# A change to a kernel

A Trainium2 kernel in raw Bass. Each change is traced through the code before it is run; then its result is given, and at the end why.

## The inputs

From the reference program:

~~~python
kernel_name = 'mk_perceiver_d1_seqx_r4_c825d0'
~~~

The reference program's inputs, by name, type and shape:

~~~text
x: float32 [32, 32, 1024]
ctx_4096: float32 [32, 257, 1024]
L0_xattn_Wq: float32 [1024, 1024]
L0_xattn_Wk: float32 [1024, 256]
L0_xattn_Wv: float32 [1024, 256]
L0_xattn_Wo: float32 [1024, 1024]
L0_attn_eta: float32 [1]
L0_ffn_gate_w: float32 [1024, 8]
L0_ffn_expert_w: float32 [8, 1024, 1024]
~~~

## The kernel

This version passes the check below. Parts that the changes do not touch are left out, as marked.

~~~python
from contextlib import ExitStack
import concourse.bass as bass
from concourse import mybir
ALU = mybir.AluOpType
ACT = mybir.ActivationFunctionType
AXX = mybir.AxisListType.X
F32 = mybir.dt.float32
F32R = mybir.dt.float32r
U32 = mybir.dt.uint32
I32 = mybir.dt.int32
P = 128
B = 32
SQ = 32
SK = 257
D = 1024
# ... lines 16 to 19 left out
NT = B * SQ // P
# ... lines 21 to 23 left out
E = 8
SKP = SK + 1
PASSES = ((0, 0), (0, 1), (1, 0))
SLOT = KC * D
SLOT_BYTES = 4 * SLOT
HIGH0, HIGH1, LOW0, LOW1, STAGE = (i * SLOT_BYTES for i in range(5))
class Shared:
    def __init__(self, nc, ctx):
        sb = lambda *a: ctx.enter_context(nc.sbuf_tensor(*a))
        sem = lambda n: ctx.enter_context(nc.semaphore(n))
# ... lines 34 to 42 left out
        self.banks = [ctx.enter_context(nc.psum_tensor(f"bank{i}", [P, 512], F32)) for i in range(8)]
        self.chunk_loaded = [sem(f"chunk_loaded{c}") for c in range(KC)]
        self.cx_loaded = [sem("cx_loaded0"), sem("cx_loaded1")]
def wait_apart(eng, sem, value, passed):
    eng.wait_ge(sem, value)
    if not known(value):
        eng.sem_inc(passed, 1)
def known(t):
    return isinstance(t, int)
class LayerNorm:
# ... lines 53 to 63 left out
        par = t % 2
# ... lines 65 to 70 left out
    def normalize(self, dve, t, out, src):
        par = t % 2
        dve.wait_ge(self.rstd_ready, t + 1)
        return dve.tensor_scalar(out, src, self.mean_var[:, par, 0:1], self.rstd[:, par:par + 1], ALU.subtract, ALU.mult)
# ... lines 75 to 77 left out
    def on_gpsimd(self, pool, t):
        par = t % 2
        pool.wait_ge(self.var_ready, t + 1)
        pool.tensor_scalar(self.var_eps[:, par:par + 1], self.mean_var[:, par, 1:2], EPS, None, ALU.add).then_inc(self.eps_added, 1)
# ... lines 82 to 92 left out
def slot_cols(s):
    return slice(s * DH, (s + 1) * DH)
TURNED_BY_SCALAR = (1, 4, 7)
def attend(nc, sh, x, wq, wk, wv, wo, context, q_dram, k_dram, vlast_dram):
    with ExitStack() as ctx:
        sb = lambda *a: ctx.enter_context(nc.sbuf_tensor(*a))
        sem = lambda n: ctx.enter_context(nc.semaphore(n))
# ... lines 100 to 286 left out
        def _(act):
# ... lines 288 to 304 left out
            def q_high(g, *units):
                if g >= 2:
                    act.wait_ge(q_stored[g % 2], 32 * (g // 2))
                for u in units:
                    act.wait_ge(q_done, UNITS * g + u + 1)
                    act.activation(qs[g % 2][0][:, :, 2 * u:2 * u + 2, :].rearrange("p b m q -> p m b q"),
                                   q_ps(UNITS * g + u)[:, :].rearrange("p (m b q) -> p m b q", m=2, q=SQ), ACT.Copy, scale=SCALE).then_inc(q_h_ready, 1)
# ... lines 312 to 350 left out
            for b in range(STEPS):
                project, next_one, heads, rest = stage(b)
                par = b % 2
                for s in range(NG):
# ... lines 355 to 358 left out
                    if heads:
                        act.wait_ge(max_done, NG * (b - 1) + s + 1)
                        act.activation(prob[:, 1 - par, s, 0:SK], s_ps[s % 2][:, 0:SK], ACT.Exp, bias=nmax[:, 1 - par, s:s + 1],
# ... lines 362 to 369 left out
                    if i in TURNED_BY_SCALAR and (rest if s < 2 else heads):
# ... lines 371 to 373 left out
                    if s == 3 and rest:
# ... lines 375 to 388 left out
        def _(dve):
# ... lines 390 to 396 left out
            def x_low(t):
                g = t // 2
                for h in range(2):
                    dve.wait_ge(xT_h_ready, 2 * t + h + 1)
                    rows = (slice(None), slice(4 * h, 4 * h + 4), slice(t % 2 * P, (t % 2 + 1) * P))
# ... lines 402 to 411 left out
            def q_low(g, *units):
                if g >= 2:
                    dve.wait_ge(q_stored[g % 2], 32 * (g // 2))
                for u in units:
                    dve.wait_ge(q_h_ready, UNITS * g + u + 1)
                    for m in range(2):
                        dve.scalar_tensor_tensor(out=qs[g % 2][1][:, :, 2 * u + m, :],
                                                 in0=q_ps(UNITS * g + u)[:, m * GT:(m + 1) * GT].rearrange("p (b q) -> p b q", q=SQ),
                                                 scalar=SCALE, in1=qs[g % 2][0][:, :, 2 * u + m, :].bitcast(F32),
                                                 op0=ALU.mult, op1=ALU.subtract).then_inc(q_l_ready, 1)
# ... lines 422 to 478 left out
            def normalize(a, i):
# ... lines 480 to 482 left out
                dve.tensor_scalar(prob[:, a % 2, i, 0:SK], prob[:, a % 2, i, 0:SK], rsums[:, i:i + 1], None, ALU.mult).then_inc(prob_ready, 1)
            for b in range(STEPS):
                project, next_one, heads, rest = stage(b)
                par = b % 2
                for s in range(NG):
# ... lines 488 to 494 left out
                    if s == 0 and rest:
# ... lines 496 to 506 left out
                    if i not in TURNED_BY_SCALAR and (rest if s < 2 else heads):
# ... lines 508 to 516 left out
        def _(pe):
# ... lines 518 to 574 left out
            def project(b, s, first):
                if s < 2 and b < B:
                    keys(b, s + 2, first)
                elif 2 <= s < 6 and b < B:
# ... lines 579 to 581 left out
                elif s >= 6 and b + 1 < B:
# ... lines 583 to 655 left out
            for b in range(STEPS):
                project_on, next_one, heads, rest = stage(b)
                for s in range(NG):
# ... lines 659 to 667 left out
                    if s == 2 and rest:
# ... lines 669 to 671 left out
                    if s < 2 and rest:
# ... lines 673 to 680 left out
MT = 2 * NT + E - 2
AHEAD = 3
COLS = MT + AHEAD
ROWS = (E - 1) * B * SQ + (COLS - E + 2) * P
FIXED = 3
HEAD = 2
HIGH_PASSES, LOW_PASS = (0, 2), 1
EARLY = NT - 3
NEVER = 1e6
GW = SQ + E
def finish(nc, sh, x, eta, gate, expert_w, out, n_dram, slot_dram):
    with ExitStack() as ctx:
        work = nc.sbuf_base - sh.base
        assert work == STAGE + 16 * D
        ctx.enter_context(nc.sbuf_tensor("work", [P, 6 * D], F32))
        sb = lambda *a: ctx.enter_context(nc.sbuf_tensor(*a))
        sem = lambda n: ctx.enter_context(nc.semaphore(n))
        ident, banks, oT, wo_s, w, chunk_loaded = sh.ident, sh.banks, sh.oT, sh.wo, sh.w, sh.chunk_loaded
        x_in, acc = sh.at("x_in2", STAGE, [P, 2, D]), sh.at("acc", STAGE, [P, 2, D])
        x2, y, x3, n = (sh.at(name, STAGE + 8 * D * (i + 1), [P, 2, D]) for i, name in enumerate(("x2", "y", "x3", "n")))
        raw = sh.at("raw", STAGE + 8 * D, [P, KC, D])
        first_raw = [sh.at("expert0_raw", LOW0, [P, KC, D]), sh.at("expert1_raw", LOW1, [P, KC, D])]
        rows = [sb("rows_h", [P, 2, D], F32R), sb("rows_l", [P, 2, D], F32R)]
        ot = [part[:, :, :].rearrange("p a (c n) -> p a c n", n=P) for part in rows]
# ... lines 705 to 712 stand in the diff
        var_eps2, var_eps3 = sb("var_eps2", [P, 1], F32), sb("var_eps3", [P, 1], F32)
        rstd2, rstd3 = sb("rstd2", [P, 1], F32), sb("rstd3", [P, 1], F32)
        shift3 = sb("shift3", [P, 1], F32)
        minus_half = sb("minus_half", [P, 1], F32)
        std_plus_one = sb("std_plus_one", [P, 2, 1], F32)
        gated = sb("gated", [P, 2, E], F32)
        scaled_gated = sb("scaled_gated", [P, 2, E], F32)
        low = sb("low", [P, 1], F32)
        prob = sb("prob2", [P, SQ], F32)
        psum_row = sb("psum_row", [P, 1], F32)
        scale = sb("scale", [P, 2, 1], F32)
        probT = sb("probT", [P, P], F32)
# ... lines 725 to 733 left out
        before = sb("before", [P, E], F32)
        short = sb("short", [1, FIXED], F32)
# ... lines 736 to 738 left out
        slot = sb("slot", [P, 2 * NT], I32)
# ... lines 740 to 743 left out
        entries = sb("entries", [P, 4 * NT], I32)
        no_tokens = sb("no_tokens", [P, 2 * ROWS // P], I32)
# ... lines 746 to 750 left out
        zero8 = sb("zero8", [P, E], F32)
        tile_iota = sb("tile_iota", [1, COLS], F32)
        reached = sb("reached", [1, COLS, E], F32)
        start = sb("start", [1, COLS, E], F32)
        expert, opened, number, place, splits, only = (sb(name, [1, COLS], F32) for name in ("expert", "opened", "number", "place", "splits", "only"))
        o_ps, t_ps, r_ps, g_ps, e_ps = banks[0:2], banks[2:4], banks[4:6], banks[6], banks[7]
        y_ps = [banks[0:2], banks[4:6]]
        mix_cols, rank_cols, count_cols = slice(0, E), slice(64, 64 + E), slice(128, 128 + E)
        x_loaded = [sem("x2_loaded0"), sem("x2_loaded1")]
        small_loaded, slots_cleared, consts = sem("small_loaded"), sem("slots_cleared"), sem("consts")
        ot_h_ready, ot_l_ready, xo_done = sem("ot_h_ready"), sem("ot_l_ready"), sem("xo_done")
        x2_ready, stats2_ready, var2_ready, eps2_added, rstd2_ready, std_ready, y_ready, u_ready = (
            sem("x2_ready"), sem("stats2_ready"), sem("var2_ready"), sem("eps2_added"), sem("rstd2_ready"),
            sem("std_ready"), sem("y_ready"), sem("u_ready"))
        t_done, t_copied, g_done, gated_ready, low_ready, prob_ready, probT_ready = (
            sem("t_done"), sem("t_copied"), sem("g_done"), sem("gated_ready"), sem("low_ready"), sem("prob_ready"), sem("probT_ready"))
        psr_ready, scale_ready, r_done, mix_done, x3_ready = (
            sem("psr_ready"), sem("scale_ready"), sem("r_done"), sem("mix_done"), sem("x3_ready"))
        stats3_ready, var3_ready, eps3_added, rstd3_ready, shift3_ready, n_ready = (
            sem("stats3_ready"), sem("var3_ready"), sem("eps3_added"), sem("rstd3_ready"), sem("shift3_ready"), sem("n_ready"))
        x3_stored = [sem("x3_stored0"), sem("x3_stored1")]
        route, gap_ready, egap_ready, both_ready, rank_done, rows_ready = (
            sem("route"), sem("gap_ready"), sem("egap_ready"), sem("both_ready"), sem("rank_done"), sem("rows_ready"))
        early_counted, shortage, padded = sem("early_counted"), sem("shortage"), sem("padded")
# ... lines 775 to 785 stand in the diff
            return eng.value_load(tiles[0:1, what, bass.ds(i - FIXED, 1)], min_val=0, max_val=most)
# ... lines 787 to 804 stand in the diff
        block = ctx.enter_context(nc.Block(no_gpsimd_drain=True))
        @block.sync
        def _(sp):
            def load_x(t):
                sp.dma_start(x_in[:, t % 2, :], x[t * P:(t + 1) * P, :]).then_inc(x_loaded[t % 2], 16)
            def load_first(e, c):
                sp.dma_start(first_raw[e][:, c, :], expert_w[e, c * P:(c + 1) * P, :]).then_inc(chunk_loaded[c], 16)
            def store(t):
                sp.wait_ge(x3_ready, 2 * t + 2)
                sp.dma_start(out[t * P:(t + 1) * P, :], x3[:, t % 2, :]).then_inc(x3_stored[t % 2], 16)
                sp.wait_ge(n_ready, t + 1)
                sp.dma_start(n_dram[t * P:(t + 1) * P, :], n[:, t % 2, :]).then_inc(x3_stored[t % 2], 16)
            load_x(0)
            load_x(1)
            for b in range(BT):
                sp.dma_start(yT[:, :, b, SQ:GW], gate.rearrange("(c p) e -> p c e", p=P)).then_inc(small_loaded, 16)
            sp.dma_start(eta_sb[:, :], eta.rearrange("(a b) -> a b", a=1).to_broadcast([P, 1])).then_inc(small_loaded, 16)
            sp.wait_ge(consts, 12)
            sp.dma_start(slot_dram.rearrange("(p n) o -> p (n o)", p=P), no_tokens[:, :]).then_inc(slots_cleared, 16)
            for c in range(KC):
                load_first(0, c)
            for t in range(NT + 2):
                if 1 <= t < NT - 1:
                    sp.wait_ge(x2_ready, 2 * t)
                    load_x(t + 1)
                if t == EARLY + 2:
# ... lines 831 to 837 stand in the diff
                        load_first(1, c)
                if on(t, 2):
                    store(t - 2)
# ... lines 841 to 856 stand in the diff
                for c in range(KC):
                    sp.wait_ge(w_l_ready, KC * e - KC + c + 1)
                    load_chunk(e, c)
        @block.gpsimd
        def _(pool):
            pool.memset(probT[:, :], 0.0).then_inc(consts, 1)
            pool.memset(ones[:, :], 1.0).then_inc(consts, 1)
            pool.memset(before[:, :], 0.0).then_inc(consts, 1)
            pool.iota(no_tokens[:, :], [[1, 2 * ROWS // P]], base=B * SQ, channel_multiplier=2 * ROWS // P).then_inc(consts, 1)
            pool.memset(zero8[:, :], 0.0).then_inc(consts, 1)
            pool.iota(expert_iota[:, :], [[1, E]], base=0, channel_multiplier=0, allow_small_or_imprecise_dtypes=True).then_inc(consts, 1)
            pool.iota(region[:, :], [[B * SQ, E]], base=0, channel_multiplier=0, allow_small_or_imprecise_dtypes=True).then_inc(consts, 1)
            pool.iota(entries[:, :].rearrange("p (t k c) -> p t k c", k=2, c=2)[:, :, :, 0], [[P, NT], [0, 2]], base=0,
                      channel_multiplier=1).then_inc(consts, 1)
            pool.iota(steps128[:, :, :], [[0, E], [P, NT]], base=0, channel_multiplier=0, allow_small_or_imprecise_dtypes=True).then_inc(consts, 1)
            pool.iota(tile_iota[:, :], [[1, COLS]], base=0, channel_multiplier=0, allow_small_or_imprecise_dtypes=True).then_inc(consts, 1)
            pool.memset(only[:, :], 0.0).then_inc(consts, 1)
            pool.memset(minus_half[:, :], -0.5).then_inc(consts, 1)
            pool.wait_ge(consts, 12)
            pool.affine_select(out=earlier[:, :], in_=ones[:, :], compare_op=ALU.is_gt, fill=0.0, base=0,
                               pattern=[[1, P]], channel_multiplier=-1).then_inc(consts, 1)
            pool.memset(steps128[:, 1:E, 0:1], -1.0).then_inc(consts, 1)
            pool.memset(steps128[:, 0, 0:2], NEVER).then_inc(consts, 1)
            pool.memset(steps128[:, 1, 1:2], NEVER).then_inc(consts, 1)
            pool.wait_ge(slots_cleared, 16)
            def norm_y(t):
                pool.wait_ge(var2_ready, t + 1)
                pool.tensor_scalar(var_eps2[:, :], mean_var2[:, 1:2], EPS, None, ALU.add).then_inc(eps2_added, 1)
                pool.wait_ge(eps2_added, t + 1)
                pool.tensor_tensor(rstd2[:, :], var_eps2[:, :], minus_half[:, :], ALU.pow).then_inc(rstd2_ready, 1)
            def deviation(t):
# ... lines 888 to 890 left out
                pool.tensor_scalar(std_plus_one[:, t % 2, :], var_eps2[:, :], rstd2[:, 0:1], 1.0, ALU.mult, ALU.add).then_inc(std_ready, 1)
            def add_y(t):
# ... lines 893 to 895 left out
                for h in range(2):
                    cols = slice(h * 512, (h + 1) * 512)
                    pool.tensor_tensor(x3[:, t % 2, cols], x2[:, t % 2, cols], y[:, t % 2, cols], ALU.add).then_inc(u_ready, 1)
            def norm_n(t):
                pool.wait_ge(var3_ready, t + 1)
                pool.tensor_scalar(var_eps3[:, :], mean_var3[:, 1:2], EPS, None, ALU.add).then_inc(eps3_added, 1)
                pool.wait_ge(eps3_added, t + 1)
                if t >= 1:
                    pool.wait_ge(n_ready, t)
                    pool.wait_ge(egap_ready, t)
                pool.tensor_tensor(rstd3[:, :], var_eps3[:, :], minus_half[:, :], ALU.pow).then_inc(rstd3_ready, 1)
                pool.wait_ge(rstd3_ready, t + 1)
                pool.tensor_scalar(shift3[:, :], mean_var3[:, 0:1], rstd3[:, 0:1], -1.0, ALU.mult, ALU.mult).then_inc(shift3_ready, 1)
            def scatter_slots(t):
                pool.wait_ge(rows_ready, t + 1)
                for c in range(2):
                    pool.indirect_dma_start(slot_dram, bass.IndirectOffsetOnAxis(ap=slot[:, 2 * t + c:2 * t + c + 1], axis=0),
                                            entries[:, 4 * t + 2 * c:4 * t + 2 * c + 2], None).then_inc(scattered, 16)
            def first_row(i):
# ... lines 915 to 949 stand in the diff
                    deviation(t - 1)
                    add_y(t - 1)
                if on(t, 2):
                    norm_n(t - 2)
                    if t == EARLY + 2:
                        for par in range(2):
# ... lines 956 to 1014 stand in the diff
        def _(act):
            def ot_high(t):
                if t >= 2:
                    act.wait_ge(xo_done, 2 * t - 2)
                act.activation(ot[0][:, t % 2, :, :], oT[:, t, :, :], ACT.Copy).then_inc(ot_h_ready, 1)
            def copy_y(t):
                if t >= 1:
                    act.wait_ge(g_done, t)
                for h in range(2):
                    act.wait_ge(t_done, 2 * t + h + 1)
                    act.activation(yT[:, 4 * h:4 * h + 4, :, 0:SQ], t_ps[h][:, :].rearrange("p (k b q) -> p k b q", k=4, q=SQ),
                                   ACT.Copy).then_inc(t_copied, 1)
            def exp_gap(t):
                act.wait_ge(gap_ready, t + 1)
                act.wait_ge(rstd3_ready, t + 1)
                act.activation(egap[:, :], gap[:, :], ACT.Exp, scale=rstd3[:, 0:1]).then_inc(egap_ready, 1)
            def normalize_n(t):
# ... lines 1032 to 1034 left out
                act.activation(n[:, t % 2, :], x3[:, t % 2, :], ACT.Identity, bias=shift3[:, 0:1], scale=rstd3[:, 0:1]).then_inc(n_ready, 1)
            def shares(t):
                act.wait_ge(low_ready, t + 1)
                act.activation(prob[:, :], g_ps[:, 0:SQ], ACT.Exp, bias=low[:, 0:1], scale=-1.0,
                               accum_out=psum_row[:, :]).then_inc(prob_ready, 1)
            def first_high(e, *chunks):
                for c in chunks:
                    if e == 0:
                        act.wait_ge(ot_l_ready, c + 1)
                    else:
                        act.wait_ge(xo_done, 2 * NT)
                    act.wait_ge(chunk_loaded[c], 48 + 16 * e)
                    act.activation(w[0][:, e * SLOT + c * D:e * SLOT + (c + 1) * D], first_raw[e][:, c, :], ACT.Copy).then_inc(w_h_ready, 1)
            def rows_high(i, par):
                if known(i) and i < 2:
                    act.wait_ge(xo_done, 2 * NT - 2 + 2 * i)
                else:
                    act.wait_ge(y_done, 2 * i - 2)
# ... lines 1053 to 1058 stand in the diff
                    ot_high(t + 1)
                if 1 <= t < NT:
                    first_high(0, t - 1)
                if t == NT - 1:
                    first_high(0, NT - 1)
                if t == NT:
                    rows_high(0, 0)
                if on(t, 1):
                    copy_y(t - 1)
                if on(t, 2):
                    exp_gap(t - 2)
                    normalize_n(t - 2)
                if on(t, 1):
                    shares(t - 1)
# ... lines 1073 to 1095 stand in the diff
            def ot_low(t):
                dve.wait_ge(ot_h_ready, t + 1)
                dve.tensor_tensor(ot[1][:, t % 2, :, :], oT[:, t, :, :], ot[0][:, t % 2, :, :].bitcast(F32), ALU.subtract).then_inc(ot_l_ready, 1)
            def add_x(t, h):
                par = t % 2
                cols = slice(h * 512, (h + 1) * 512)
                dve.wait_ge(x_loaded[par], 16 * (t // 2) + 16)
                if t >= 2:
                    dve.wait_ge(u_ready, 2 * t - 2)
                dve.wait_ge(xo_done, 2 * t + h + 1)
                dve.tensor_tensor(x2[:, par, cols], o_ps[h][:, :], x_in[:, par, cols], ALU.add).then_inc(x2_ready, 1)
            def moments(t):
                par = t % 2
                for h in range(2):
                    dve.wait_ge(x2_ready, 2 * t + h + 1)
# ... lines 1111 to 1115 left out
            def normalize_y(t):
                par = t % 2
                dve.wait_ge(rstd2_ready, t + 1)
                dve.tensor_scalar(y[:, par, :], x2[:, par, :], mean_var2[:, 0:1], rstd2[:, 0:1], ALU.subtract, ALU.mult).then_inc(y_ready, 1)
            def add_mixed(t):
                par = t % 2
                dve.wait_ge(scale_ready, t + 1)
                for h in range(2):
                    cols = slice(h * 512, (h + 1) * 512)
                    dve.wait_ge(u_ready, 2 * t + h + 1)
                    dve.wait_ge(r_done, 2 * t + h + 1)
                    dve.scalar_tensor_tensor(out=x3[:, par, cols], in0=r_ps[h][:, :], scalar=scale[:, par, :],
                                             in1=x3[:, par, cols], op0=ALU.mult, op1=ALU.add).then_inc(x3_ready, 1)
# ... lines 1129 to 1140 left out
            def route_tile(t):
# ... lines 1142 to 1144 left out
                chain(dve.scalar_tensor_tensor(out=logits[:, :], in0=e_ps[:, mix_cols], scalar=scale[:, par, :],
                                               in1=scaled_gated[:, par, :], op0=ALU.mult, op1=ALU.add))
# ... lines 1147 to 1154 left out
                dve.tensor_tensor(both[:, :], hot[:, 0, :], hot[:, 1, :], ALU.add).then_inc(both_ready, 1)
            def rank_tile(t):
                dve.wait_ge(egap_ready, t + 1)
                chain(dve.tensor_scalar(denom[:, :], egap[:, :], 1.0, None, ALU.add))
                weight = [entries[:, 4 * t + 2 * k + 1:4 * t + 2 * k + 2].bitcast(F32) for k in range(2)]
                chain(dve.reciprocal(weight[0], denom[:, :]))
                dve.tensor_tensor(weight[1], egap[:, :], weight[0], ALU.mult)
                dve.wait_ge(rank_done, t + 1)
                chain(dve.tensor_tensor(ranked[:, :], e_ps[:, rank_cols], region[:, :], ALU.add))
                dve.tensor_tensor(before[:, :], before[:, :], both[:, :], ALU.add)
                chain(dve.tensor_tensor(row[:, :, :], hot[:, :, :], ranked[:, :].unsqueeze(1).to_broadcast([P, 2, E]), ALU.mult))
                chain(dve.tensor_reduce(slot_f[:, :], row[:, :, :], AXX, ALU.add))
                chain(dve.tensor_copy(slot[:, 2 * t:2 * t + 2], slot_f[:, :]))
                dve.sem_inc(rows_ready, 1)
            def turn_shares(t):
                par = t % 2
                if t == 0:
                    dve.wait_ge(consts, 16)
# ... lines 1173 to 1178 left out
                for b in range(BT):
                    q = slice(b * SQ, (b + 1) * SQ)
                    o = dve.transpose(probT[q, q], prob[q, :])
                o.then_inc(probT_ready, 1)
                dve.tensor_tensor(gated[:, par, :], g_ps[:, SQ:GW], zero8[:, :], ALU.add).then_inc(gated_ready, 1)
                dve.wait_ge(std_ready, t + 1)
                dve.tensor_tensor(scaled_gated[:, par, :], g_ps[:, SQ:GW], std_plus_one[:, par, :].to_broadcast([P, E]),
                                  ALU.mult).then_inc(gated_ready, 1)
                dve.reciprocal(scale[:, par, :], psum_row[:, :]).then_inc(psr_ready, 1)
                dve.wait_ge(psr_ready, t + 1)
                dve.tensor_tensor(scale[:, par, :], scale[:, par, :], eta_sb[:, :], ALU.mult).then_inc(scale_ready, 1)
            def first_low(e, *chunks):
                for c in chunks:
                    high, rest = (part[:, e * SLOT + c * D:e * SLOT + (c + 1) * D] for part in w)
                    dve.wait_ge(w_h_ready, KC * e + c + 1)
                    dve.tensor_tensor(rest, first_raw[e][:, c, :], high.bitcast(F32), ALU.subtract).then_inc(w_l_ready, 1)
            def pad_first_tiles():
                dve.wait_ge(early_counted, 1)
                dve.tensor_scalar(short[:, :], e_ps[0:1, count_cols][:, 0:FIXED], -1.0, float(P), ALU.mult, ALU.add).then_inc(shortage, 1)
                dve.wait_ge(shortage, 1)
                dve.scalar_tensor_tensor(out=before[0:1, 0:FIXED], in0=short[:, :], scalar=0.0, in1=before[0:1, 0:FIXED],
                                         op0=ALU.max, op1=ALU.add).then_inc(padded, 1)
                dve.wait_ge(padded, 1)
            def rows_low(i, par):
                for h in range(2):
# ... lines 1204 to 1216 stand in the diff
                    add_x(t - 1, 1)
                    moments(t - 1)
                    if t == EARLY + 2:
                        pad_first_tiles()
                    if t == NT:
                        rows_low(0, 0)
                    normalize_y(t - 1)
                if on(t, 2):
                    add_mixed(t - 2)
                    route_tile(t - 2)
                if t + 1 < NT:
                    ot_low(t + 1)
# ... lines 1229 to 1232 left out
                if on(t, 2) and t < NT:
                    rank_tile(t - 2)
                if t == NT - 1:
                    first_low(0, NT - 1)
                if on(t, 1):
                    turn_shares(t - 1)
                if t == NT:
                    first_low(1, 0)
                if t >= NT:
                    rank_tile(t - 2)
                if t == NT:
                    first_low(1, 1)
# ... lines 1245 to 1251 stand in the diff
                    o.then_inc(plan, 1)
                done[0] += len(together)
                dve.wait_ge(plan, done[0])
            dve.wait_ge(counted, 1)
            then(dve.tensor_tensor(over[:, :, :], e_ps[:, count_cols].unsqueeze(2).to_broadcast([P, E, NT]), steps128[:, :, :], ALU.is_gt))
            then(dve.tensor_reduce(n_tiles[:, :], over[:, :, :], AXX, ALU.add))
            then(dve.tensor_tensor_scan(first[:, :], n_tiles[:, :], zero8[:, :], 0.0, ALU.add, ALU.add))
            last = first[0:1, E - 1:E]
            then(dve.tensor_tensor(begin[:, :], first[:, :], n_tiles[:, :], ALU.subtract),
                 dve.tensor_tensor(tiles[:, 3, :], tile_iota[:, :], last.to_broadcast([1, COLS]), ALU.is_lt),
                 dve.tensor_copy(tiles[:, 4, 0:1], last))
            begin_b = begin[0:1, :].unsqueeze(1).to_broadcast([1, COLS, E])
            then(dve.tensor_tensor(reached[:, :, :], tile_iota[:, :].unsqueeze(2).to_broadcast([1, COLS, E]), begin_b, ALU.is_ge))
            then(dve.tensor_tensor(start[:, :, :], reached[:, :, :], begin_b, ALU.mult),
                 dve.tensor_reduce(expert[:, :], reached[:, :, :], AXX, ALU.add))
            then(dve.tensor_reduce(opened[:, :], start[:, :, :], AXX, ALU.max),
                 dve.tensor_scalar(tiles[:, 0, :], expert[:, :], -1.0, None, ALU.add),
                 dve.tensor_scalar(splits[:, :], expert[:, :], float(E), None, ALU.is_lt),
                 dve.tensor_tensor(only[:, 0:COLS - 1], expert[:, 1:COLS], expert[:, 0:COLS - 1], ALU.is_gt))
            then(dve.tensor_tensor(number[:, :], tile_iota[:, :], opened[:, :], ALU.subtract),
                 dve.scalar_tensor_tensor(out=splits[:, :], in0=expert[:, :], scalar=1.0, in1=splits[:, :], op0=ALU.is_gt, op1=ALU.mult))
            then(dve.scalar_tensor_tensor(out=place[:, :], in0=expert[:, :], scalar=2.5, in1=number[:, :], op0=ALU.is_lt, op1=ALU.add),
# ... lines 1274 to 1307 stand in the diff
            def product(t, unit):
                h = unit // 4
                if unit == 0:
                    pe.wait_ge(ot_l_ready, t + 1)
                if unit % 4 == 0 and t >= 1:
                    pe.wait_ge(x2_ready, 2 * t - 1 + h)
                for k in range(unit % 4 * 2, unit % 4 * 2 + 2):
                    for m, (a, b) in enumerate(PASSES):
                        o = pe.matmul(o_ps[h][:, :], ot[a][:, t % 2, k, :], wo_s[b][:, k, h * 512:(h + 1) * 512],
                                      start=(k == 0 and m == 0), stop=(k == KC - 1 and m == 2))
                if unit % 4 == 3:
                    o.then_inc(xo_done, 1)
# ... lines 1320 to 1339 left out
            def mix(t):
                if t == 0:
                    pe.wait_ge(consts, 16)
# ... lines 1343 to 1349 left out
                if t == EARLY:
# ... lines 1351 to 1360 left out
            def turn_rows(i, par):
                pe.wait_ge(xg_loaded, 16 * HEAD if known(i) and i < HEAD else 16 * i + 16)
                for k in range(KC):
                    if k % 4 == 0:
                        if known(i) and i == 0:
# ... lines 1366 to 1368 left out
                        if known(i) and i == 1:
                            pe.wait_ge(t_copied, 2 * NT - 1 + k // 4)
                    o = pe.transpose(t_ps[k // 4][:, k % 4 * P:(k % 4 + 1) * P], xg[:, par, k * P:(k + 1) * P], ident[:, :])
                    if k % 4 == 3:
                        o.then_inc(gT_done, 1)
            def fixed_products(i, h, passes, chunks):
                for k in chunks:
                    for m in passes:
                        a, b = PASSES[m]
                        o = pe.matmul(y_ps[i % 2][h][:, :], gT[a][:, i % 2, k * P:(k + 1) * P],
# ... lines 1379 to 1381 left out
            def first_tile(*chunks):
                for k in chunks:
                    if k == 0:
                        pe.wait_ge(gT_l_ready, 2)
                        pe.wait_ge(x2_ready, 2 * NT)
                    pe.wait_ge(w_l_ready, k + 1)
                    for h in range(2):
                        o = fixed_products(0, h, range(3), [k])
                        if k == KC - 1:
                            o.then_inc(y_done, 1)
            def second_tile():
# ... lines 1393 to 1398 left out
                for h in range(2):
# ... lines 1400 to 1404 left out
                    o.then_inc(y_done, 1)
            def third_tile():
                pe.wait_ge(gT_l_ready, 6)
                pe.wait_ge(acc_ready, 2)
                for h in range(2):
                    if h == 1:
                        turn_rows(3, 1)
                    fixed_products(2, h, range(3), range(KC)).then_inc(y_done, 1)
            for t in range(NT):
                for unit in range(KC):
                    if unit == 1 and t == EARLY + 2:
                        count(EARLY, early_counted)
# ... lines 1417 to 1427 left out
            first_tile(0)
            turn_y(NT - 1)
            first_tile(1)
            products_of_rows(NT - 1)
            first_tile(2)
            rank(NT - 2)
            mix(NT - 1)
            first_tile(3, 4)
            rank(NT - 1)
            first_tile(5)
            count(NT, counted)
            first_tile(6, 7)
# ... lines 1440 to 1446 stand in the diff
                pe.wait_ge(gT_l_ready, 2 * i + 2)
                pe.wait_ge(acc_ready, 2 * i - 2)
                for unit in range(KC):
                    h = unit // 4
                    if unit == 4:
                        turn_rows(i + 1, 1 - par)
                    for k in range(unit % 4 * 2, unit % 4 * 2 + 2):
                        for m, (a, b) in enumerate(PASSES):
                            o = pe.matmul(y_ps[par][h][:, :], gT[a][:, par, k * P:(k + 1) * P],
                                          w[b][:, bass.ds(slot_at + (k * D + h * 512), 512)],
                                          start=(k == 0 and m == 0), stop=(k == KC - 1 and m == 2))
                    if unit % 4 == 3:
                        o.then_inc(y_done, 1)
            planned_tiles(pe, step)
def program(nc, x, context, wq, wk, wv, wo, eta, gate, expert_w, out):
    scratch = lambda name, shape, dt: nc.dram_tensor(name, shape, dt, kind="Internal").ap()
# ... lines 1463 to 1465 left out
    n_dram = scratch("n_scratch", [B * SQ, D], F32)
    slot_dram = scratch("slot_scratch", [ROWS, 2], I32)
    with ExitStack() as ctx:
        sh = Shared(nc, ctx)
        attend(nc, sh, x, wq, wk, wv, wo, context, q_dram, k_dram, vlast_dram)
        finish(nc, sh, x, eta, gate, expert_w, out, n_dram, slot_dram)
# ... lines 1472 to 1494 left out
~~~

## The check

Each version is built for the chip and then run in the instruction-level simulator with its race detector on. The run must end, and the outputs must be finite and agree with the reference within bounds. A version can fail by a data race, a semaphore race, a deadlock, NaN or inf, wrong values, a read of memory that it has not written, or a refusal by the build. The simulator fills memory that was never written with NaN and refuses most reads of bytes that still belong to an earlier tile.

## Change 1, to the kernel above

~~~diff
--- before.py
+++ after.py
@@ -705,8 +705,8 @@
         gT = rows
         xg = sb("xg", [P, 2, D], F32)
         yT = sb("yT", [P, KC, BT, GW], F32)
-        tiles = sb("tiles", [1, 11, COLS], I32)
-        idx, idx_out = sb("idx", [P, 2, 2], I32), sb("idx_out", [P, 2, 2], I32)
+        tiles = sb("tiles", [1, 9, COLS], I32)
+        idx = sb("idx", [P, 4, 2], I32)
         eta_sb = sb("eta_sb", [P, 1], F32)
         stats2, stats3 = sb("stats2", [P, 2, 6], F32), sb("stats3", [P, 2, 6], F32)
         mean_var2, mean_var3 = sb("mean_var2", [P, 2], F32), sb("mean_var3", [P, 2], F32)
@@ -775,11 +775,11 @@
         scattered, counted, plan = sem("scattered"), sem("counted"), sem("plan")
         w_h_ready, w_l_ready = sem("w_h_ready"), sem("w_l_ready")
         gT_done, gT_h_ready, gT_l_ready = sem("gT_done"), sem("gT_h_ready"), sem("gT_l_ready")
-        fixed_idx_loaded, last_idx_loaded, last_idx_out_loaded = sem("fixed_idx_loaded"), sem("last_idx_loaded"), sem("last_idx_out_loaded")
-        idx_loaded, idx_out_loaded, xg_loaded, acc_loaded = sem("idx_loaded"), sem("idx_out_loaded"), sem("xg_loaded"), sem("acc_loaded")
+        fixed_idx_loaded, last_idx_loaded = sem("fixed_idx_loaded"), sem("last_idx_loaded")
+        idx_loaded, xg_loaded = sem("idx_loaded"), sem("xg_loaded")
         y_done, acc_ready, passed = sem("y_done"), sem("acc_ready"), sem("passed")
         written = [sem("written0"), sem("written1")]
-        PLANNED = 33
+        PLANNED = 27
         def on(t, lag):
             return 0 <= t - lag < NT
         def entry(eng, i, what, most):
@@ -787,18 +787,19 @@
         def planned_tiles(eng, step):
             last = FIXED + MT
             group = 4
-            def from_tile(i, parity, left):
+            assert FIXED == 3
+            def from_tile(i, place, left):
                 with eng.If(entry(eng, i, 3, 1) > 0):
-                    step(i, parity)
+                    step(i, place)
                     if left > 1:
-                        from_tile(i + 1, 1 - parity, left - 1)
+                        from_tile(i + 1, (place + 1) % 4, left - 1)
             eng.wait_ge(plan, PLANNED)
-            step(FIXED, FIXED % 2)
+            step(FIXED, FIXED)
             with eng.Fori(0, (last - FIXED - 1) // group) as several:
-                from_tile(group * several + FIXED + 1, (FIXED + 1) % 2, group)
+                from_tile(group * several + FIXED + 1, (FIXED + 1) % 4, group)
             rest = (last - FIXED - 1) % group
             if rest:
-                from_tile(last - rest, (last - rest) % 2, rest)
+                from_tile(last - rest, (last - rest) % 4, rest)
         def fixed_rows(i):
             row = (0, B * SQ, P)[i]
             return slot_dram[row:row + P, :]
@@ -831,7 +832,6 @@
                     sp.wait_ge(scattered, 32 * EARLY)
                     for i in range(HEAD):
                         sp.dma_start(idx[:, i, :], fixed_rows(i)).then_inc(fixed_idx_loaded, 16)
-                        sp.dma_start(idx_out[:, i, :], fixed_rows(i)).then_inc(fixed_idx_loaded, 16)
                 if t == NT:
                     sp.wait_ge(xo_done, 2 * NT)
                     for c in range(KC):
@@ -841,16 +841,13 @@
             def load_chunk(e, c):
                 sp.dma_start(raw[:, c, :], expert_w[bass.ds(e, 1), c * P:(c + 1) * P, :].rearrange("o p n -> p (o n)")).then_inc(chunk_loaded[c], 16)
             sp.wait_ge(scattered, 32 * NT)
-            sp.wait_ge(xg_loaded, 16 * HEAD)
-            sp.dma_start(idx[:, 0, :], fixed_rows(2)).then_inc(last_idx_loaded, 16)
+            sp.dma_start(idx[:, 2, :], fixed_rows(2)).then_inc(last_idx_loaded, 16)
             sp.wait_ge(u_ready, 2 * NT)
             sp.wait_ge(x3_ready, 2 * NT)
             for par in range(2):
                 sp.wait_ge(x3_stored[par], 32 * NT // 2)
             for c in range(4):
                 load_chunk(2, c)
-            sp.wait_ge(written[0], 16)
-            sp.dma_start(idx_out[:, 0, :], fixed_rows(2)).then_inc(last_idx_out_loaded, 16)
             for c in range(4, KC):
                 load_chunk(2, c)
             with sp.Fori(3, E) as e:
@@ -915,35 +912,25 @@
                 e = entry(pool, i, 0, E - 1)
                 j = entry(pool, i, 1, COLS - E + 1)
                 return pool.snap(e * (B * SQ) + j * P, min_val=0, max_val=ROWS - P)
-            def load_idx(dst, i, par):
-                return pool.dma_start(dst[:, par, :], slot_dram[bass.ds(first_row(i), P), :])
+            def load_idx(i, place):
+                return pool.dma_start(idx[:, place, :], slot_dram[bass.ds(first_row(i), P), :])
             def tokens_of(i):
                 return EARLY * P if known(i) and i < HEAD else B * SQ
-            def gather(i, par):
+            def gather(i, place):
                 if known(i) and i < HEAD:
-                    pool.wait_ge(fixed_idx_loaded, 32 * HEAD)
+                    pool.wait_ge(fixed_idx_loaded, 16 * HEAD)
                 elif known(i) and i < FIXED:
                     pool.wait_ge(last_idx_loaded, 16)
                 else:
                     wait_apart(pool, idx_loaded, 16 * i - 16 * (FIXED - 1), passed)
                 tokens = tokens_of(i)
-                pool.indirect_dma_start(xg[:, par, :], None, n_dram[0:tokens, :], bass.IndirectOffsetOnAxis(ap=idx[:, par, 0:1], axis=0),
+                pool.indirect_dma_start(xg[:, place % 2, :], None, n_dram[0:tokens, :], bass.IndirectOffsetOnAxis(ap=idx[:, place, 0:1], axis=0),
                                         bounds_check=tokens - 1, oob_is_err=False).then_inc(xg_loaded, 16)
-            def gather_out(i, par):
-                if known(i) and i < HEAD:
-                    pool.wait_ge(fixed_idx_loaded, 32 * HEAD)
-                elif known(i) and i < FIXED:
-                    pool.wait_ge(last_idx_out_loaded, 16)
-                else:
-                    wait_apart(pool, idx_out_loaded, 16 * i - 16 * (FIXED - 1), passed)
-                tokens = tokens_of(i)
-                pool.indirect_dma_start(acc[:, par, :], None, out[0:tokens, :], bass.IndirectOffsetOnAxis(ap=idx_out[:, par, 0:1], axis=0),
-                                        bounds_check=tokens - 1, oob_is_err=False).then_inc(acc_loaded, 16)
-            def scatter(i, par):
+            def scatter(i, place):
                 wait_apart(pool, acc_ready, 2 * i + 2, passed)
                 tokens = tokens_of(i)
-                pool.indirect_dma_start(out[0:tokens, :], bass.IndirectOffsetOnAxis(ap=idx_out[:, par, 0:1], axis=0), acc[:, par, :], None,
-                                        bounds_check=tokens - 1, oob_is_err=False).then_inc(written[par], 16)
+                pool.indirect_dma_start(out[0:tokens, :], bass.IndirectOffsetOnAxis(ap=idx[:, place, 0:1], axis=0), acc[:, place % 2, :], None,
+                                        bounds_check=tokens - 1, oob_is_err=False, compute_op=ALU.add).then_inc(written[place % 2], 16)
             for t in range(NT + 2):
                 if on(t, 1):
                     norm_y(t - 1)
@@ -956,59 +943,40 @@
                             pool.wait_ge(x3_stored[par], 32 * ((EARLY + 1 - par) // 2))
                         for i in range(HEAD):
                             gather(i, i)
-                    if t == EARLY + 3:
-                        pool.wait_ge(x2_ready, 2 * NT - 2)
-                        gather_out(0, 0)
                     scatter_slots(t - 2)
-            scatter(0, 0)
             for par in range(2):
                 pool.wait_ge(x3_stored[par], 32 * NT // 2)
             pool.wait_ge(xg_loaded, 16 * HEAD)
             pool.wait_ge(gT_done, 2)
-            gather(2, 0)
-            pool.wait_ge(x2_ready, 2 * NT)
-            pool.wait_ge(written[0], 16)
-            gather_out(1, 1)
+            gather(2, 2)
+            scatter(0, 0)
             pool.wait_ge(plan, PLANNED)
-            load_idx(idx, 3, 1).then_inc(idx_loaded, 16)
+            load_idx(3, 3).then_inc(idx_loaded, 16)
             pool.wait_ge(xg_loaded, 48)
             pool.wait_ge(gT_done, 4)
-            gather(3, 1)
-            load_idx(idx, 4, 0).then_inc(idx_loaded, 16)
+            gather(3, 3)
+            pool.wait_ge(written[0], 16)
+            load_idx(4, 0).then_inc(idx_loaded, 16)
             scatter(1, 1)
-            pool.wait_ge(written[1], 16)
-            gather_out(2, 0)
-            load_idx(idx_out, 3, 1).then_inc(idx_out_loaded, 16)
             pool.wait_ge(xg_loaded, 64)
             pool.wait_ge(gT_done, 6)
             gather(4, 0)
-            load_idx(idx, 5, 1).then_inc(idx_loaded, 16)
-            def others(i):
-                return [pool.value_load(tiles[0:1, 7 + p, bass.ds(i - FIXED, 1)], min_val=16, max_val=16 * MT) for p in range(2)]
-            other_experts = others(FIXED)
-            scatter(2, 0)
-            for p in range(2):
-                wait_apart(pool, written[p], other_experts[p], passed)
-            gather_out(FIXED, FIXED % 2)
-            def step(i, par):
+            pool.wait_ge(written[1], 16)
+            load_idx(5, 1).then_inc(idx_loaded, 16)
+            scatter(2, 2)
+            def step(i, place):
+                par = place % 2
                 pool.wait_ge(gT_done, 2 * i + 2)
                 wait_apart(pool, xg_loaded, 16 * i + 32, passed)
-                gather(i + 2, par)
+                gather(i + 2, (place + 2) % 4)
                 wait_apart(pool, written[1 - par], 8 * (i + par), passed)
-                load_idx(idx_out, i + 1, 1 - par).then_inc(idx_out_loaded, 16)
-                load_idx(idx, i + 3, 1 - par).then_inc(idx_loaded, 16)
-                other_experts = others(i + 1)
-                scatter(i, par)
-                for p in range(2):
-                    wait_apart(pool, written[p], other_experts[p], passed)
-                gather_out(i + 1, 1 - par)
+                load_idx(i + 3, (place + 3) % 4).then_inc(idx_loaded, 16)
+                scatter(i, place)
             used = pool.value_load(tiles[0:1, 4, 0:1], min_val=E - 1, max_val=MT)
-            every_scatter = [pool.value_load(tiles[0:1, 9 + p, 0:1], min_val=16, max_val=16 * MT) for p in range(2)]
+            every_scatter = [pool.value_load(tiles[0:1, 7 + p, 0:1], min_val=16, max_val=16 * MT) for p in range(2)]
             planned_tiles(pool, step)
             pool.wait_ge(idx_loaded, used * 16 + 16 * 3)
-            pool.wait_ge(idx_out_loaded, used * 16 + 16)
             pool.wait_ge(xg_loaded, used * 16 + 16 * (FIXED + 2))
-            pool.wait_ge(acc_loaded, used * 16 + 16 * (FIXED + 1))
             for p in range(2):
                 pool.wait_ge(written[p], every_scatter[p])
         @block.scalar
@@ -1053,6 +1021,15 @@
                 for h in range(2):
                     act.wait_ge(gT_done, 2 * i + h + 1)
                     act.activation(gT[0][:, par, h * 512:(h + 1) * 512], t_ps[h][:, :], ACT.Copy).then_inc(gT_h_ready, 1)
+            def scale_rows(i, place, h):
+                if known(i) and i < 2:
+                    act.wait_ge(consts, 16)
+                    act.wait_ge(x2_ready, 2 * NT - 2 + 2 * i)
+                else:
+                    act.wait_ge(written[place % 2], 8 * (i - place % 2))
+                act.wait_ge(y_done, 2 * i + h + 1)
+                act.activation(acc[:, place % 2, h * 512:(h + 1) * 512], y_ps[place % 2][h][:, :], ACT.Identity, bias=zero8[:, 0:1],
+                               scale=idx[:, place, 1:2].bitcast(F32)).then_inc(acc_ready, 1)
             ot_high(0)
             for t in range(NT + 2):
                 if t + 1 < NT:
@@ -1073,23 +1050,31 @@
                 if t == NT:
                     first_high(1, 0, 1, 2, 3)
             first_high(1, 4, 5, 6, 7)
+            scale_rows(0, 0, 0)
             rows_high(1, 1)
+            scale_rows(0, 0, 1)
             rows_high(2, 0)
+            for h in range(2):
+                scale_rows(1, 1, h)
+            scale_rows(2, 2, 0)
             rows_high(3, 1)
+            scale_rows(2, 2, 1)
             def split_high(e, slot, half):
                 for c in range(half * KC // 2, (half + 1) * KC // 2):
                     act.wait_ge(chunk_loaded[c], 16 * e + 48)
                     act.activation(w[0][:, bass.ds(slot + c * D, D)], raw[:, c, :], ACT.Copy).then_inc(w_h_ready, 1)
-            def step(i, par):
+            def step(i, place):
                 e = entry(act, i, 0, E - 1)
                 for half, what in ((1, 5), (0, 2), (1, 6)):
                     if what == 2:
-                        rows_high(i + 1, 1 - par)
+                        scale_rows(i, place, 0)
+                        rows_high(i + 1, 1 - place % 2)
                     flag = entry(act, i, what, 1)
                     with act.If(flag > 0):
                         if half == 0:
                             act.wait_ge(y_done, 2 * i)
                         split_high(e + 1, (e + 1) % 2 * SLOT, half)
+                scale_rows(i, place, 1)
             planned_tiles(act, step)
         @block.vector
         def _(dve):
@@ -1204,13 +1189,6 @@
                     dve.wait_ge(gT_h_ready, 2 * i + h + 1)
                     dve.tensor_tensor(gT[1][:, par, h * 512:(h + 1) * 512], t_ps[h][:, :],
                                       gT[0][:, par, h * 512:(h + 1) * 512].bitcast(F32), ALU.subtract).then_inc(gT_l_ready, 1)
-            def add_out(i, par):
-                wait_apart(dve, acc_loaded, 16 * i + 16, passed)
-                for h in range(2):
-                    wait_apart(dve, y_done, 2 * i + h + 1, passed)
-                    cols = slice(h * 512, (h + 1) * 512)
-                    dve.scalar_tensor_tensor(out=acc[:, par, cols], in0=y_ps[par][h][:, :], scalar=idx_out[:, par, 1:2].bitcast(F32),
-                                             in1=acc[:, par, cols], op0=ALU.mult, op1=ALU.add).then_inc(acc_ready, 1)
             ot_low(0)
             for t in range(NT + 2):
                 if on(t, 1):
@@ -1245,7 +1223,6 @@
             first_low(1, 2, 3)
             rows_low(1, 1)
             first_low(1, 4)
-            add_out(0, 0)
             done = [0]
             def then(*together):
                 for o in together:
@@ -1274,34 +1251,28 @@
                  dve.scalar_tensor_tensor(out=tiles[:, 5, :], in0=number[:, :], scalar=1.0, in1=splits[:, :], op0=ALU.is_equal, op1=ALU.mult),
                  dve.scalar_tensor_tensor(out=tiles[:, 2, :], in0=number[:, :], scalar=0.0, in1=splits[:, :], op0=ALU.is_equal, op1=ALU.mult),
                  dve.scalar_tensor_tensor(out=splits[:, :], in0=number[:, :], scalar=0.0, in1=splits[:, :], op0=ALU.is_equal, op1=ALU.mult),
-                 *[dve.tensor_scalar(tiles[:, 7 + p, :], opened[:, :], float(p), None, ALU.add) for p in range(2)],
-                 *[dve.tensor_scalar(tiles[:, 9 + p, 0:1], last, float(p), None, ALU.add) for p in range(2)])
+                 *[dve.tensor_scalar(tiles[:, 7 + p, 0:1], last, float(p), None, ALU.add) for p in range(2)])
             then(dve.tensor_tensor(tiles[:, 6, :], only[:, :], splits[:, :], ALU.mult),
                  dve.scalar_tensor_tensor(out=tiles[:, 1, :], in0=expert[:, :], scalar=1.5, in1=place[:, :], op0=ALU.is_lt, op1=ALU.add),
-                 *[dve.tensor_scalar(tiles[:, 7 + p, :], tiles[:, 7 + p, :], 1, 4, ALU.logical_shift_right, ALU.logical_shift_left) for p in range(2)],
-                 *[dve.tensor_scalar(tiles[:, 9 + p, 0:1], tiles[:, 9 + p, 0:1], 1, 4, ALU.logical_shift_right, ALU.logical_shift_left) for p in range(2)])
-            then(*[dve.tensor_scalar(tiles[:, 7 + p, :], tiles[:, 7 + p, :], 32.0 - 16 * p, None, ALU.add) for p in range(2)],
-                 *[dve.tensor_scalar(tiles[:, 9 + p, 0:1], tiles[:, 9 + p, 0:1], 32.0 - 16 * p, None, ALU.add) for p in range(2)])
+                 *[dve.tensor_scalar(tiles[:, 7 + p, 0:1], tiles[:, 7 + p, 0:1], 1, 4, ALU.logical_shift_right, ALU.logical_shift_left) for p in range(2)])
+            then(*[dve.tensor_scalar(tiles[:, 7 + p, 0:1], tiles[:, 7 + p, 0:1], 32.0 - 16 * p, None, ALU.add) for p in range(2)])
             assert done[0] == PLANNED
             first_low(1, 5, 6, 7)
             rows_low(2, 0)
-            add_out(1, 1)
             rows_low(3, 1)
-            add_out(2, 0)
             def split_lows(e, slot, half):
                 for c in range(half * KC // 2, (half + 1) * KC // 2):
                     dve.wait_ge(w_h_ready, KC * e + c + 1)
                     dve.tensor_tensor(w[1][:, bass.ds(slot + c * D, D)], raw[:, c, :],
                                       w[0][:, bass.ds(slot + c * D, D)].bitcast(F32), ALU.subtract).then_inc(w_l_ready, 1)
-            def step(i, par):
+            def step(i, place):
                 e = entry(dve, i, 0, E - 1)
                 for half, what in ((1, 5), (0, 2), (1, 6)):
                     if what == 2:
-                        rows_low(i + 1, 1 - par)
+                        rows_low(i + 1, 1 - place % 2)
                     flag = entry(dve, i, what, 1)
                     with dve.If(flag > 0):
                         split_lows(e + 1, (e + 1) % 2 * SLOT, half)
-                add_out(i, par)
             planned_tiles(dve, step)
         @block.tensor
         def _(pe):
@@ -1440,7 +1411,8 @@
             turn_rows(1, 1)
             second_tile()
             third_tile()
-            def step(i, par):
+            def step(i, place):
+                par = place % 2
                 e = entry(pe, i, 0, E - 1)
                 slot_at = pe.snap(e % 2 * SLOT, min_val=0, max_val=SLOT)
                 pe.wait_ge(w_l_ready, KC * e + KC)
~~~

### Trace

1. The diff, in order.
- `tiles` shrinks from 11 to 9 rows. `idx` becomes `[P, 4, 2]` and `idx_out` goes.
- The semaphores `last_idx_out_loaded`, `idx_out_loaded` and `acc_loaded` go. `PLANNED` becomes 27.
- `planned_tiles` passes a place modulo 4 instead of a parity.
- On sync, the `idx_out` loads go, with `sp.wait_ge(xg_loaded, 16 * HEAD)` and `sp.wait_ge(written[0], 16)`. The latter stood between loads of expert 2's chunks 0..3 and 4..7.
- On gpsimd, `gather_out` goes, and `scatter` gains `compute_op=ALU.add`. Waits on `written` are rearranged.
- On scalar, the new `scale_rows` writes `acc` from `y_ps`. On vector, `add_out` goes and the plan loses instructions.
- On tensor, the parity is taken from the place.

2. Plan count. Each of the three last `then` groups loses two instructions, so 33 - 6 = 27. Rows 0..8 of `tiles` are all that remain in use: 7 and 8 hold the final counts. This agrees with `PLANNED = 27`.

3. Do the four places of `idx` survive long enough? Place 0 is loaded for tile 0. Gather 0, `scale_rows(0)` and scatter 0 read it; `load_idx(4, 0)` follows `pool.wait_ge(written[0], 16)`, which scatter 0 meets after `acc_ready` 2. `load_idx(5, 1)` follows `written[1]` 16. In step 3, `load_idx(6, 2)` follows `written[0] >= 8 * 3 + 8 = 32`, that is scatters 0 and 2. In step 4, place 3 is reloaded after `written[1] >= 32`, scatters 1 and 3. Gather `i + 2` waits for `idx_loaded >= 16 * i`: at i = 3 that is 48, the loads of 3, 4 and 5, with no later load issued. The places are safe.

4. Accumulating scatters: can two overlap on `out`? The Trainium skill's DMA page says an accumulate reads its destination and writes it later, so an earlier accumulate's semaphore must be awaited. Scatter 1 follows `written[0]` 16, scatter 2 follows `written[1]` 16, and scatter 3 follows `written[0]` 32. Each follows its predecessor. Scatter 0 now follows both `x3_stored[par]` waits at 32 * 8 // 2 = 128, so the base rows are in `out`. Accumulation issued from gpsimd is legal. Closed.

5. `acc` and PSUM. `acc` shares bytes with `x_in`. `scale_rows(0)` waits for `x2_ready` 14, the last reader of half 0 being tile 6; `scale_rows(1)` waits for 16. Tile 2 waits for `written[0]` 16, tile 3 for `written[1]` 16, tile 4 for `written[0]` 32. PE overwrites `y_ps[par]` only after `acc_ready` reaches 2 * i - 2: at i = 3 that is 4, tiles 0 and 1 scaled. `third_tile` waits for 2. `zero8` is covered by `consts` 16, and an SBUF scale and bias per partition are legal for an activation.

6. Does the new order on scalar stop? `scale_rows(0, 0, 0)` needs `y_done` 1, given after `first_tile(6, 7)`. `rows_high(3, 1)` needs `turn_rows(3, 1)`, which sits in `third_tile` between the two halves and needs gather 3. Gather 3 needs the plan and `gT_done` 4. The plan needs `rows_low(1, 1)`, hence `rows_high(1, 1)`, which follows `y_done` 1 only. In step 3, half 0's `y_done` 7 comes before `turn_rows(4, 0)`. No cycle appears in the printed lines.

7. The removed waits on sync. `idx[:, 2, :]` is a fresh place, so dropping the `xg_loaded` wait is harmless. The `written[0]` wait stood before
   `for c in range(4, KC): load_chunk(2, c)`.
   Those DMAs increment `chunk_loaded[c]`. Earlier increments on the same semaphore come from `load_first(1, c)`, issued at t == NT. Scalar waits in `first_high(1, 4, 5, 6, 7)`: `act.wait_ge(chunk_loaded[c], 48 + 16 * e)`, 64 for e = 1. Expert 2 brings the count to 80. Question: is scalar's wait for 64 ordered before expert 2's increments?

8. For chunks 0..3 it is. `first_high(1, 0, 1, 2, 3)` runs on scalar at t = 8, before `normalize_n(7)` at t = 9. Sync's store of tile 7 waits for `n_ready` 8, and `load_chunk(2, 0..3)` comes after it.

9. For chunks 4..7, `first_high(1, 4, 5, 6, 7)` follows the loop, so it is later than `normalize_n(7)`. Formerly `written[0] >= 16` meant scatter 0 was done, hence `acc_ready` 2 from `add_out(0, 0)`. On vector that followed `rows_low(1, 1)`, which waits for `gT_h_ready` of `rows_high(1, 1)`, which follows `first_high(1, 4, 5, 6, 7)` on scalar. That chain put all four waits for 64 before the loads.

10. What is left on sync between `load_first(1, 4)` and `load_chunk(2, 4)`?
- `scattered` 256 needs `rank_tile(7)` and `egap_ready` 8, from scalar at t = 9, before those waits.
- `u_ready` 16 and `x3_ready` 16 come from pool and vector for tile 7.
- `x3_stored` 128 needs `n_ready` 8, also before them.
- `load_first(1, c)`'s own completion is awaited by sync nowhere.

   None depends on `first_high(1, 4)` having passed its wait.

11. With numbers: `chunk_loaded[4]` stands at 48 while expert 1's chunk is in flight. Sync may issue `load_chunk(2, 4)` then. Its 16 increments and expert 1's 16 both lead towards 80, and the wait for 64 can be met by a mixture. The DMA page says that one queue does not give completion order, and that two DMAs in flight on one semaphore can pass a wait before the first has landed. The data buffers differ (`LOW1` against `raw`), so the fault is in the semaphore. The same holds for chunks 5, 6 and 7.

12. Remaining SP loads: for e = 3 on, `sp.wait_ge(w_l_ready, KC * e - KC + c + 1)` follows the split of the earlier chunk, so those increments are ordered. The pool's closing waits match the loads and gathers in form.

13. Weighing: the accumulating scatters, index places and PSUM reads are all ordered. The one open place is `chunk_loaded[4..7]`, where the deleted `written[0]` wait held expert 2's increments behind scalar's waits for 64. It should be reported as a semaphore race, because the missing order does not depend on timing. The residual doubt is whether the detector treats DMAs of one queue as ordered.

Verdict before the run: it fails with a semaphore race (chance of passing: 24 in 100).

### Result

The version passed the check. It also gave the right result on a Trainium2 chip.

## Why change 1 passed

A near version read memory that it had not written, or went out of bounds:

~~~text
RuntimeError: Attempt to read data for sbuf tensor no_bias (id: 75) accessed memory that's potentially conflicting with
  - kvl (line 98, 
~~~

From that version to this one:

~~~diff
--- before.py
+++ after.py
@@ -708,5 +708,4 @@
         tiles = sb("tiles", [1, 9, COLS], I32)
         idx = sb("idx", [P, 4, 2], I32)
-        no_bias = sb("no_bias", [P, 1], F32)
         eta_sb = sb("eta_sb", [P, 1], F32)
         stats2, stats3 = sb("stats2", [P, 2, 6], F32), sb("stats3", [P, 2, 6], F32)
@@ -1025,9 +1024,10 @@
             def scale_rows(i, place, h):
                 if known(i) and i < 2:
+                    act.wait_ge(consts, 16)
                     act.wait_ge(x2_ready, 2 * NT - 2 + 2 * i)
                 else:
                     act.wait_ge(written[place % 2], 8 * (i - place % 2))
                 act.wait_ge(y_done, 2 * i + h + 1)
-                act.activation(acc[:, place % 2, h * 512:(h + 1) * 512], y_ps[place % 2][h][:, :], ACT.Identity, bias=no_bias[:, 0:1],
+                act.activation(acc[:, place % 2, h * 512:(h + 1) * 512], y_ps[place % 2][h][:, :], ACT.Identity, bias=zero8[:, 0:1],
                                scale=idx[:, place, 1:2].bitcast(F32)).then_inc(acc_ready, 1)
             ot_high(0)
~~~

The riskiest new read is the bias of `scale_rows`. The near version declared `no_bias = sb("no_bias", [P, 1], F32)` and passed `bias=no_bias[:, 0:1]`. No line that differs writes it, and no common line can, since this version has no such tensor. The read therefore reached bytes that the message reports as potentially conflicting with `kvl`. This version passes `bias=zero8[:, 0:1]`. Pool writes those bytes with `pool.memset(zero8[:, :], 0.0).then_inc(consts, 1)`, and scalar first runs `act.wait_ge(consts, 16)`. The count is 12, plus one `affine_select` and three memsets, so 16 covers the memset. The rule, that a new tensor must be written before it is read, is inferred from the message and the stated check.

The feared `chunk_loaded` mixture is closed as well. Sync issues `load_first(1, c)` at `t == NT`, before `store(6)` and `store(7)`. It then waits for `x3_stored[par]` to reach 128, which is every increment of both semaphores. The Trainium skill's DMA page says that a completion increment lands only after every earlier write of that SDMA engine, and that a 128-partition transfer uses all 16. So expert 1's increments have landed before `load_chunk(2, 4)` is issued. Whether the checker follows the same reasoning, no run shows.

The trace in hindsight. Step 10 went wrong: "`load_first(1, c)`'s own completion is awaited by sync nowhere." It looked only for a chain through scalar's wait. The stores of tiles 6 and 7 are issued on sync after those loads, on the same 16 engines, and `sp.wait_ge(x3_stored[par], 32 * NT // 2)` waits for all their increments. By the DMA page's strongly ordered write, `chunk_loaded[4]` is then 64, not 48 as step 11 says. Scalar's late wait for 64 can therefore be met only with expert 1's increments present. Step 13 then called the order missing, independent of timing; the order is present, so the predicted semaphore race was false.

Step 4 also left one warning of that page unvisited: an accumulating scatter loses additions if an index repeats within one DMA. Each tile holds one expert's rows, and a token's two choices should be different experts; the lines that pick them are left out.

Step 5 was right about `zero8` and `consts` 16, which is what the near version lacked.

To carry over. When a removed wait leaves two DMAs counting on one semaphore, check whether the first uses all 16 engines and its queue still awaits in full a later 16-engine DMA of its own before it issues the second. For a new bias operand, find the write under that name and the wait that covers it.
